# A change to a kernel

A Trainium2 kernel in Tile for eight cores. Each change is traced through the code before it is run; then its result is given, and at the end why.

## The inputs

From the reference program:

~~~python
kernel_name = 'mk_conv_seq_d1_conv_nchw512_be1c3b'
_drawn_inputs = setup_float32
def setup_float32(seed: int = 0):
    np.random.seed(seed)
    _w = jnp.asarray
    def _rec_inputs():
        import jax
        import jax.numpy as jnp
        _gk = jax.random.key(0)
        x = 7.22e-05 + 1 * jax.random.normal(jax.random.fold_in(_gk, 1), (16, 512, 32, 32), jnp.float32)
        return x
    x = _rec_inputs()
    def _L0_conv_setup():
        import jax, jax.numpy as jnp
        import numpy as np
        EPS_W = 0.0001
        EPS_PIX = 1e-08
        B_CONTRIB = 0.3
        def normalize_weight(w, eps=EPS_W):
            O = w.shape[0]
            fan_in = w.size // O
            wf = w.reshape(O, fan_in)
            n = jnp.linalg.norm(wf, axis=1, keepdims=True)
            alpha = np.float32(np.sqrt(1.0 / fan_in, dtype=np.float32))
            return (wf / (eps + alpha * n)).reshape(w.shape)
        def pixnorm(x, eps=EPS_PIX):
            return x / jnp.sqrt(jnp.mean(x * x, axis=-1, keepdims=True) + eps)
        key = jax.random.key(0)
        k1, k2, k3 = jax.random.split(key, 3)
        B, C, H, W = (16, 512, 32, 32)
        x = jax.random.normal(k1, (B, C, H, W), dtype=jnp.float32)
        w_proj = jax.random.normal(k2, (3 * C, C, 1, 1), dtype=jnp.float32)
        w_out = jax.random.normal(k3, (C, C, 1, 1), dtype=jnp.float32)
        return {'x': x, 'w_proj': w_proj, 'w_out': w_out}
    _L0_conv_all = _L0_conv_setup()
    _L0_conv_in = {k: v for k, v in _L0_conv_all.items() if k in ('w_proj', 'w_out', )}
    del _L0_conv_all
    return {
        "x": x,
        "L0_conv_w_proj": _L0_conv_in["w_proj"],
        "L0_conv_w_out": _L0_conv_in["w_out"],
    }
def setup_float32(seed=0):
    import zlib
    import numpy as np
    out = dict(_drawn_inputs(seed))
    spreads = {}
    factors = {}
    for name, (base, spread) in spreads.items():
        noise = np.random.default_rng([zlib.crc32(name.encode()), seed]).standard_normal(out[name].shape)
        drawn = base * np.exp(spread * noise) if base else spread * noise
        out[name] = jnp.asarray(drawn.astype(out[name].dtype))
    for name, factor in factors.items():
        out[name] = (out[name] * factor).astype(out[name].dtype)
    return out
def setup_inputs():
    return {k: jnp.asarray(v).astype(jnp.bfloat16) for k, v in setup_float32(0).items()}
~~~

## The kernel

This version passes the check below.

~~~python
import heapq
import math
from collections import deque
from concourse import mybir, bass
from concourse.libnrt import PhysicalAddress, get_dma_mask_from_physical, logical_to_physical_core_id
from concourse.masks import make_identity
BF = mybir.dt.bfloat16
F32 = mybir.dt.float32
ACT = mybir.ActivationFunctionType
ALU = mybir.AluOpType
ET = mybir.EngineType
AX = mybir.AxisListType
NB, CT, NP, NQ, N = 2, 4, 4, 4, 1024
WIN, NST, NMM = 2, 2, 4
EPS_W, EPS_PIX, B_C = 1e-4, 1e-8, 0.3
A_C = 1.0 - B_C
DIV = math.sqrt(A_C * A_C + B_C * B_C)
def input_shard_spec():
    return {"x": (("core_a", "core_b", "hbm"), None, None, None)}
def kernel(tc, ins, outs):
    nc = tc.nc
    x, wp, wo, out = ins["x"], ins["L0_conv_w_proj"], ins["L0_conv_w_out"], outs[0]
    PE, V, S, G = nc.tensor, nc.vector, nc.scalar, nc.gpsimd
    xv = x[:, :, :, :].rearrange("b (t p) h w -> b p t (h w)", p=128)
    ov = out[:, :, :, :].rearrange("b (t p) h w -> b t p (h w)", p=128)
    wpv = wp[:, :, :, :].rearrange("(p e t d) c u v -> e d p t (c u v)", p=NP, e=2, t=3, d=64)
    wov = wo[:, :, :, :].rearrange("(t p) c u v -> p t (c u v)", p=128)
    events = [(0, 0, 4, 0, 512), (0, 0, 4, 512, 512), (1, 0, 4, 0, 512), (1, 0, 4, 512, 256),
              (1, 0, 2, 768, 256), (1, 2, 2, 768, 256)]
    from contextlib import ExitStack
    with ExitStack() as es:
        pool = lambda name, bufs, **k: es.enter_context(tc.tile_pool(name=name, bufs=bufs, **k))
        cp = pool("const", 1)
        dp = pool("dram", 1, space=bass.MemoryType.DRAM)
        wk = pool("work", 3)
        qkp = pool("qk", 4)
        ppool = pool("probs", 5)
        ps_s = pool("ps_s", NST, space=bass.MemoryType.PSUM)
        ps_m = pool("ps_m", NMM, space=bass.MemoryType.PSUM)
        land = [dp.tile([7, nt, 128, nf], BF, name=f"land{i}") for i, (b, t0, nt, f0, nf) in enumerate(events)]
        ys = [cp.tile([128, nt, nf], BF, name=f"y{i}") for i, (b, t0, nt, f0, nf) in enumerate(events)]
        cc = es.enter_context(tc.collective(
            replica_groups=[list(range(8))], shared_outs=[l[:] for l in land], sems=len(events)))
        es.enter_context(tc.manual_schedule(engines={ET.PE, ET.Pool, ET.DVE, ET.Activation}))
        wr = cp.tile([128, NP, 3, 512], BF, name="wr")
        wor = cp.tile([128, CT, 512], BF, name="wor")
        xs = [cp.tile([128, CT, N], BF, name=f"x{b}") for b in range(NB)]
        for e, q in ((0, nc.sync), (1, nc.scalar)):
            q.dma_start(out=wr[e * 64:e * 64 + 64, 0], in_=wpv[e][:, 0])
        for f, q in ((0, nc.sync), (512, nc.scalar)):
            q.dma_start(out=xs[0][:, :, f:f + 512], in_=xv[0][:, :, f:f + 512])
        for p in range(1, NP):
            for e in range(2):
                nc.sync.dma_start(out=wr[e * 64:e * 64 + 64, p], in_=wpv[e][:, p])
        nc.sync.dma_start(out=wor[:], in_=wov)
        nc.sync.dma_start(out=xs[1][:], in_=xv[1])
        ident = cp.tile([128, 128], BF, name="ident")
        make_identity(nc, ident[:])
        epsc = cp.tile([128, 1], F32, name="epsc")
        G.memset(epsc[:], EPS_PIX)
        S.preload_act_table_set("natural_log_exp_and_others")
        ev, seq, free = [], [0], dict(PE=0.0, ACT=0.0, DVE=0.0, POOL=0.0)
        done, mm, nm = {}, [0.0] * NMM, [0]
        def push(t, chain):
            if chain:
                seq[0] += 1
                heapq.heappush(ev, (t, seq[0], chain))
        def drain_events(t):
            while ev and ev[0][0] <= t:
                t0, _, chain = heapq.heappop(ev)
                opts, mark = chain[0]
                if isinstance(opts, (int, float)):
                    e = t0 + opts
                else:
                    eng, dur, emit = min(opts, key=lambda o: max(t0, free[o[0]]) + o[1])
                    e = free[eng] = max(t0, free[eng]) + dur
                    emit()
                if mark is not None:
                    mark(e)
                push(e + 60, chain[1:])
        def dn(*name):
            return lambda e: done.__setitem__(name, e + 100)
        def fr(*name):
            k = nm[0] % NMM
            nm[0] += 1
            mm[k] = 1e17
            def mark(e):
                mm[k] = e + 60
                if name:
                    done[name] = e + 100
            return mark
        wnorm = cp.tile([128, 16], F32, name="wnorm")
        wscale = cp.tile([128, 16], F32, name="wscale")
        wT = [cp.tile([128, CT, 384], BF, name=f"wT{p}") for p in range(NP)]
        woT = [cp.tile([128, CT, 128], BF, name=f"woT{c}") for c in range(CT)]
        def w_prep(srcs, col, mul, names, t0):
            n, left, ws_ = len(srcs), [len(srcs)], wscale[:, col:col + len(srcs)]
            def square(i, act):
                sq = wk.tile([128, 512], BF, name="wsq")
                acc = wnorm[:, col + i:col + i + 1]
                if act:
                    S.activation(sq[:], srcs[i], ACT.Square, accum_out=acc)
                else:
                    V.scalar_tensor_tensor(out=sq[:], in0=srcs[i], scalar=1.0, in1=srcs[i], op0=ALU.mult, op1=ALU.mult,
                                           accum_out=acc)
            def root():
                S.activation(ws_, wnorm[:, col:col + n], ACT.Ln)
                S.activation(ws_, ws_, ACT.Exp, scale=0.5)
            def inv():
                V.tensor_scalar(ws_, ws_, EPS_W * math.sqrt(512.0), 1.0 / mul, op0=ALU.add, op1=ALU.mult)
                V.reciprocal(ws_, ws_)
            def scale(i):
                scaled[names[i]] = wk.tile([128, 512], BF, name="ws", bufs=6)
                V.tensor_scalar(scaled[names[i]][:], srcs[i], wscale[:, col + i:col + i + 1], None, op0=ALU.mult)
            def last(e):
                left[0] -= 1
                if not left[0]:
                    push(e + 60, [([("ACT", 200, root)], None), ([("DVE", 200, inv)], None)] +
                         [([("DVE", 260, lambda i=i: scale(i))], dn("s", *names[i])) for i in range(n)])
            for i in range(n):
                push(t0, [([("ACT", 620, lambda i=i: square(i, True)), ("DVE", 600, lambda i=i: square(i, False))], last)])
        scaled = {}
        def w_transpose(name, dst):
            pt = ps_m.tile([128, CT, 128], BF, name="pt", tag="mm")
            for c in range(CT):
                PE.transpose(pt[:, c, :], scaled[name][:, c * 128:c * 128 + 128], ident[:])
            return [([("DVE", 331, lambda: V.tensor_copy(dst, pt[:]))], fr(*name))]
        qkv = {}
        def qkv_proj(b, p, t):
            if t == 0:
                d = dict(
                    raw=wk.tile([128, 8, 384], BF, name="raw"), ve=qkp.tile([128, 8, 2, 65], BF, name="ve"),
                    qkT=qkp.tile([128, 2, N], BF, name="qkT"), ms=wk.tile([128, 8, 6], F32, name="ms"),
                    r=wk.tile([128, 8, 6], BF, name="r"), qkn=wk.tile([128, 8, 256], BF, name="qkn"))
                qkv[b, p] = d
                G.memset(d["ve"][:, :, :, 64:65], 1.0)
            d = qkv[b, p]
            raw, ms, r = d["raw"], d["ms"], d["r"]
            pm = ps_m.tile([128, 384], F32, name="pm", tag="mm")
            for c in range(CT):
                PE.matmul(pm[:], xs[b][:, c, t * 128:t * 128 + 128], wT[p][:, c, :], start=c == 0, stop=c == CT - 1)
            chain = [([("DVE", 465, lambda: V.tensor_copy(raw[:, t, :], pm[:])),
                       ("ACT", 500, lambda: S.copy(raw[:, t, :], pm[:]))], fr())]
            if t % 2:
                two = raw[:, t - 1:t + 1, :]
                sq = [None]
                def square(act):
                    sq[0] = wk.tile([128, 2, 384], BF, name="sq")
                    if act:
                        S.activation(sq[0][:], two, ACT.Square)
                    else:
                        G.tensor_tensor(sq[0][:], two, two, op=ALU.mult)
                chain.append(([("ACT", 750, lambda: square(True)), ("POOL", 1600, lambda: square(False))], None))
                chain.append(([("DVE", 865, lambda: V.tensor_reduce(
                    ms[:, t - 1:t + 1, :], sq[0][:].rearrange("p t (s d) -> p t s d", d=64), axis=AX.X, op=ALU.add))],
                    dn("R", b, p, t)))
            if t % 4 == 3:
                hs = slice(t - 3, t + 1)
                rw = raw[:, hs, :].rearrange("p t (s d) -> p t s d", d=64)
                def root():
                    ln = wk.tile([128, 4, 6], F32, name="ln")
                    S.activation(ln[:], ms[:, hs, :], ACT.Ln, bias=epsc[:, 0:1], scale=1.0 / 64)
                    S.activation(r[:, hs, :], ln[:], ACT.Exp, scale=-0.5)
                def qk_(eng):
                    eng.tensor_tensor(d["qkn"][:, hs, :].rearrange("p t (s d) -> p t s d", d=64), rw[:, :, 0:4, :],
                                      r[:, hs, 0:4].unsqueeze(3).to_broadcast([128, 4, 4, 64]), op=ALU.mult)
                def v_():
                    G.tensor_tensor(d["ve"][:, hs, :, 0:64], rw[:, :, 4:6, :],
                                    r[:, hs, 4:6].unsqueeze(3).to_broadcast([128, 4, 2, 64]), op=ALU.mult)
                chain.append(([("ACT", 400, root)], None))
                chain.append(([("POOL", 1900, lambda: qk_(G)), ("DVE", 1140, lambda: qk_(V))], dn("A", b, p, t)))
                chain.append(([("POOL", 1000, v_)], dn("V", b, p, t // 4)))
            return chain
        def qkv_transpose(b, p, h):
            d = qkv[b, p]
            pt = ps_m.tile([128, 2, 512], BF, name="pt", tag="mm")
            for s_ in range(2):
                for i in range(4):
                    PE.transpose(pt[:, s_, i * 128:i * 128 + 128], d["qkn"][:, h * 4 + i, s_ * 128:s_ * 128 + 128], ident[:])
            return [([("DVE", 600, lambda: V.tensor_copy(d["qkT"][:, :, h * 512:h * 512 + 512], pt[:])),
                  ("ACT", 960, lambda: S.copy(d["qkT"][:, :, h * 512:h * 512 + 512], pt[:]))], fr("T", b, p, h))]
        probs = {}
        def scores(u, jj):
            b, p, q = u
            if jj == 0:
                probs[u] = ppool.tile([128, 4, 2, 2, 256], BF, name="P")
            qkT = qkv[b, p]["qkT"]
            st = ps_s.tile([128, 2, 2, 256], F32, name="st")
            for k in range(2):
                j = 2 * jj + k
                for e in range(2):
                    sl = slice(e * 64, e * 64 + 64)
                    PE.matmul(st[:, e, k, :], qkT[sl, 1, j * 128:j * 128 + 128], qkT[sl, 0, q * 256:q * 256 + 256],
                              start=True, stop=True)
            return st
        def exps(u, jj, st):
            S.activation(probs[u][:, jj], st[:], ACT.Exp, scale=0.125)
        oall, oT = {}, {}
        def av(u):
            b, p, q = u
            P, ve = probs[u], qkv[b, p]["ve"]
            po = ps_m.tile([128, 2, 2, 65], F32, name="po", tag="mm")
            for e in range(2):
                for i in range(2):
                    for j in range(8):
                        PE.matmul(po[:, i, e, :], P[:, j // 2, e, j % 2, i * 128:i * 128 + 128], ve[:, j, e, :],
                                  start=j == 0, stop=j == 7)
            def norm():
                oall[u] = wk.tile([128, 2, 2, 64], BF, name="oall")
                rl = wk.tile([128, 2, 2], F32, name="rl")
                V.reciprocal(rl[:], po[:, :, :, 64])
                V.tensor_tensor(oall[u][:], po[:, :, :, 0:64], rl[:].unsqueeze(3).to_broadcast([128, 2, 2, 64]), op=ALU.mult)
            return [([("DVE", 450, norm)], fr("AV", u))]
        def o_transpose(u):
            b, p, q = u
            if (b, q) not in oT:
                oT[b, q] = cp.tile([128, NP, 256], BF, name=f"oT{b}_{q}")
            pt = ps_m.tile([128, 256], BF, name="pt", tag="mm")
            for i in range(2):
                PE.transpose(pt[:, i * 128:i * 128 + 128], oall[u][:, i].rearrange("p e d -> p (e d)"), ident[:])
            return [([("DVE", 200, lambda: V.tensor_copy(oT[b, q][:, p, :], pt[:])),
                  ("ACT", 350, lambda: S.copy(oT[b, q][:, p, :], pt[:]))], fr("OT", u))]
        def out_proj(b, q, ch):
            pm = ps_m.tile([128, 2, 256], F32, name="pm", tag="mm")
            for c in range(2):
                for p in range(NP):
                    PE.matmul(pm[:, c, :], woT[2 * ch + c][:, p, :], oT[b, q][:, p, :], start=p == 0, stop=p == NP - 1)
            for n, (eb, t0, nt, f0, nf) in enumerate(events):
                if eb == b and t0 <= 2 * ch < t0 + nt and f0 <= q * 256 < f0 + nf:
                    break
            dst = ys[n][:, 2 * ch - t0:2 * ch - t0 + 2, q * 256 - f0:q * 256 - f0 + 256]
            def res():
                V.scalar_tensor_tensor(out=dst, in0=xs[b][:, 2 * ch:2 * ch + 2, q * 256:q * 256 + 256], scalar=A_C / DIV,
                                       in1=pm[:], op0=ALU.mult, op1=ALU.add)
            chain = [([("DVE", 598, res)], fr("Y", b, q, ch))]
            if 2 * ch + 2 == t0 + nt and q * 256 + 256 == f0 + nf:
                chain.append(([("POOL", 500, lambda: send(n))], None))
                chain.append((10000 if n < 2 else 0, None))
                chain.append(([("POOL", 500, lambda: receive(n))], None))
            return chain
        first = [True]
        def send(n):
            b, t0, nt, f0, nf = events[n]
            y, ld, sem = ys[n], land[n], cc.sems[n]
            for arm in tc.SwitchCoreId([ET.Pool, ET.SP], n=128):
                r = arm.logical % 8
                if r == 0:
                    if first[0]:
                        cc.wait_entry_barrier(synchronizes=[ld[:]])
                    nc.sync.dma_start(out=ov[b, t0:t0 + nt, :, f0:f0 + nf].rearrange("t p f -> p t f"), in_=y[:])
                else:
                    pa = PhysicalAddress.from_phys(logical_to_physical_core_id(arm.logical - r, 0))
                    mask = get_dma_mask_from_physical(arm.pa.phys, pa.phys)
                    cc.remote_dma(ld[r - 1].rearrange("t p f -> p t f"), y[:], remote_sem=sem,
                                  pid=pa.pnc, routing_id=pa.rid, dma_engine_mask=mask)
            first[0] = False
        def receive(n):
            b, t0, nt, f0, nf = events[n]
            ld, sem = land[n], cc.sems[n]
            for arm in tc.SwitchCoreId([ET.Pool, ET.SP], n=128):
                if arm.logical % 8 == 0:
                    tot = 0
                    for rr in range(1, 8):
                        ph = logical_to_physical_core_id(arm.logical + rr, 0)
                        tot += get_dma_mask_from_physical(ph, arm.pa.phys).bit_count()
                    cc.wait_inc(sem, tot, acquire=[ld[:]])
                    for rr in range(1, 8):
                        nc.sync.dma_start(out=ov[2 * rr + b, t0:t0 + nt, :, f0:f0 + nf], in_=ld[rr - 1])
        units = [(0, p, q) for p in range(NP) for q in range(NQ)]
        units += [(1, p, q) for p in range(NP) for q in range(2)] + [(1, p, q) for q in range(2, NQ) for p in range(NP)]
        pos = {u: n for n, u in enumerate(units)}
        first_use = {}
        for n, (b, p, q) in enumerate(units):
            first_use.setdefault((b, p), n)
        work = []
        def add(urg, cost, needs, name, emit):
            work.append((urg, len(work), cost, needs, name, emit))
        for (b, p), n in first_use.items():
            if b == 0:
                for t in range(3):
                    add(n - 8.0, 264, [("s", "w", p, t)], ("w", p, t),
                        lambda p=p, t=t: w_transpose(("w", p, t), wT[p][:, :, t * 128:t * 128 + 128]))
            for t in range(8):
                add(n - 6 + 0.4 * t - 9 * (n == 0), 790, [("w", p, t) for t in range(3)], ("A", b, p, t),
                    lambda b=b, p=p, t=t: qkv_proj(b, p, t))
            for h in range(2):
                add(n - 2.5 - 9 * (n == 0), 528, [("A", b, p, 4 * h + 3)], ("T", b, p, h), lambda b=b, p=p, h=h: qkv_transpose(b, p, h))
        for c in range(CT):
            add(13, 264, [("s", "wo", c)], ("wo", c), lambda c=c: w_transpose(("wo", c), woT[c][:]))
        for n, u in enumerate(units):
            b, p, q = u
            add(n + 1.6, 1056, [("P", u), ("V", b, p, 0), ("V", b, p, 1)], ("AV", u), lambda u=u: av(u))
            add(n + 2.6, 132, [("AV", u)], ("OT", u), lambda u=u: o_transpose(u))
        for b in range(NB):
            for q in range(NQ):
                last = max(pos[b, p, q] for p in range(NP))
                for ch in range(2):
                    add(last + 3.2, 1050,
                        [("OT", (b, p, q)) for p in range(NP)] + [("wo", c) for c in range(2 * ch, 2 * ch + 2)],
                        ("Y", b, q, ch), lambda b=b, q=q, ch=ch: out_proj(b, q, ch))
        work.sort(key=lambda w: w[:2])
        st_free, ns = [0.0] * NST, 0
        tiles = deque((u, jj) for u in units for jj in range(4))
        for p, t0 in enumerate((3500.0, 9000.0, 22000.0, 40000.0)):
            w_prep([wr[:, p, t_, :] for t_ in range(3)], 3 * p, 1.0, [("w", p, t_) for t_ in range(3)], t0)
        w_prep([wor[:, c, :] for c in range(CT)], 12, B_C / DIV, [("wo", c) for c in range(CT)], 55000.0)
        t = 5000.0
        HOR, SLACK, BAL = 9.0, 1600.0, 10000.0
        while work or tiles:
            drain_events(t)
            cur = pos[tiles[0][0]] if tiles else 99
            def start(need):
                return max([done.get(z, 1e18) for z in need], default=0.0)
            def pick(t, cur):
                if mm[nm[0] % NMM] <= t:
                    for i, w in enumerate(work):
                        if w[0] > cur + HOR:
                            break
                        if start(w[3]) <= t:
                            return i
                return None
            if tiles:
                n, tl = 0, list(tiles)[:WIN]
                for i, (u, jj) in enumerate(tl):
                    b, p, q = u
                    need = [("T", b, p, 0), ("T", b, p, 1)]
                    if jj == 0 and pos[u] >= 5:
                        need.append(("AV", units[pos[u] - 5]))
                    if start(need) <= t and st_free[(ns + i) % NST] <= t + 108:
                        n += 1
                    else:
                        break
                hungry = free["ACT"] - t < SLACK
                rem = sum(w[2] for w in work) + (263 + 108) * len(tiles)
                want = min(len(tl), WIN if rem > 904 * len(tiles) + BAL else 1)
                if n >= want and (hungry or pick(t, cur) is None):
                    t += 108
                    sts = []
                    for i in range(n):
                        u, jj = tiles.popleft()
                        print("MODEL", 4, t, "S", u, jj, flush=True)
                        sts.append((u, jj, scores(u, jj)))
                        t += 263
                        s0 = max(free["ACT"], t + 150)
                        free["ACT"] = s0 + 904
                        st_free[ns % NST] = free["ACT"] + 100
                        ns += 1
                        if jj == 3:
                            done["P", u] = free["ACT"] + 150
                    for s_ in sts:
                        exps(*s_)
                    t += 108
                    continue
            best = pick(t, cur)
            if best is None:
                t += 25
                if t > 1e6:
                    raise RuntimeError(f"no work can start: {[w[4] for w in work[:8]]} {tiles}")
                continue
            urg, _, cost, needs, name, emit = work.pop(best)
            print("MODEL", dict(w=4, wo=4, A=4, T=8, AV=32, OT=2, Y=8)[name[0]], t, name, flush=True)
            t += cost
            push(t + 60, emit())
        drain_events(1e9)
~~~

## The check

Each version is built for the chip and then run in the instruction-level simulator with its race detector on. The run must end, and the outputs must be finite and agree with the reference within bounds. A version can fail by a data race, a semaphore race, a deadlock, NaN or inf, wrong values, a read of memory that it has not written, or a refusal by the build. The simulator fills memory that was never written with NaN and refuses most reads of bytes that still belong to an earlier tile. Tile gives a tile its slot at its first write; tiles of one tag take their slots in the order in which the code first writes them, while other ready work may be reordered; a deadlock over slots is found when the kernel is built.

## Change 1, to the kernel above

~~~diff
--- before.py
+++ after.py
@@ -25,7 +25,7 @@
     ov = out[:, :, :, :].rearrange("b (t p) h w -> b t p (h w)", p=128)
     wpv = wp[:, :, :, :].rearrange("(p e t d) c u v -> e d p t (c u v)", p=NP, e=2, t=3, d=64)
     wov = wo[:, :, :, :].rearrange("(t p) c u v -> p t (c u v)", p=128)
-    events = [(0, 0, 4, 0, 512), (0, 0, 4, 512, 512), (1, 0, 4, 0, 512), (1, 0, 4, 512, 256),
+    events = [(0, 0, 4, 0, 512), (0, 0, 4, 512, 512), (1, 0, 4, 0, 256), (1, 0, 4, 256, 256), (1, 0, 4, 512, 256),
               (1, 0, 2, 768, 256), (1, 2, 2, 768, 256)]
     from contextlib import ExitStack
     with ExitStack() as es:
@@ -33,7 +33,7 @@
         cp = pool("const", 1)
         dp = pool("dram", 1, space=bass.MemoryType.DRAM)
         wk = pool("work", 3)
-        qkp = pool("qk", 4)
+        qkp = pool("qk", 6)
         ppool = pool("probs", 5)
         ps_s = pool("ps_s", NST, space=bass.MemoryType.PSUM)
         ps_m = pool("ps_m", NMM, space=bass.MemoryType.PSUM)
@@ -235,7 +235,7 @@
             chain = [([("DVE", 598, res)], fr("Y", b, q, ch))]
             if 2 * ch + 2 == t0 + nt and q * 256 + 256 == f0 + nf:
                 chain.append(([("POOL", 500, lambda: send(n))], None))
-                chain.append((10000 if n < 2 else 0, None))
+                chain.append((10000 if n < 2 else 6000 if n < 5 else 0, None))
                 chain.append(([("POOL", 500, lambda: receive(n))], None))
             return chain
         first = [True]
@@ -267,7 +267,8 @@
                     for rr in range(1, 8):
                         nc.sync.dma_start(out=ov[2 * rr + b, t0:t0 + nt, :, f0:f0 + nf], in_=ld[rr - 1])
         units = [(0, p, q) for p in range(NP) for q in range(NQ)]
-        units += [(1, p, q) for p in range(NP) for q in range(2)] + [(1, p, q) for q in range(2, NQ) for p in range(NP)]
+        units = units[:12] + [(0, 3, 0), (0, 3, 1), (1, 0, 0), (0, 3, 2), (1, 1, 0), (0, 3, 3), (1, 0, 1), (1, 2, 0), (1, 3, 0)]
+        units += [(1, p, 1) for p in range(1, NP)] + [(1, p, q) for q in range(2, NQ) for p in range(NP)]
         pos = {u: n for n, u in enumerate(units)}
         first_use = {}
         for n, (b, p, q) in enumerate(units):
@@ -301,11 +302,11 @@
         work.sort(key=lambda w: w[:2])
         st_free, ns = [0.0] * NST, 0
         tiles = deque((u, jj) for u in units for jj in range(4))
-        for p, t0 in enumerate((3500.0, 9000.0, 22000.0, 40000.0)):
+        for p, t0 in enumerate((3500.0, 7000.0, 22000.0, 40000.0)):
             w_prep([wr[:, p, t_, :] for t_ in range(3)], 3 * p, 1.0, [("w", p, t_) for t_ in range(3)], t0)
         w_prep([wor[:, c, :] for c in range(CT)], 12, B_C / DIV, [("wo", c) for c in range(CT)], 55000.0)
         t = 5000.0
-        HOR, SLACK, BAL = 9.0, 1600.0, 10000.0
+        HOR, SLACK, BAL = 9.0, 1600.0, 5000.0
         while work or tiles:
             drain_events(t)
             cur = pos[tiles[0][0]] if tiles else 99
~~~

### Trace

1. The diff, hunk by hunk.
- `events`: six become seven. Old event 2 (b=1, columns 0..511) splits into 2 `(1,0,4,0,256)` and 3 `(1,0,4,256,256)`; old 3, 4, 5 become 4, 5, 6. Touches `land`, `ys`, `sems`.
- `qkp` bufs 4 to 6: tags `ve`, `qkT`.
- `chain.append((10000 if n < 2 else 6000 if n < 5 else 0, None))`: moves where `receive` of events 2, 3, 4 is emitted on Pool.
- `units`: b=1 units are interleaved with p=3 of b=0; touches `pos`, `first_use`, urgencies.
- Second `w_prep` start 9000 to 7000; `BAL` 10000 to 5000: emission order.

2. Events. Does every (b, q, ch) find its event and each event send once? q=0, b=1: `f0 <= q * 256 < f0 + nf` gives n=2; q=1 gives n=3; q=2 gives n=4; q=3 gives n=5 for ch=0, n=6 for ch=1. The trigger `2 * ch + 2 == t0 + nt and q * 256 + 256 == f0 + nf`: event 2 at ch=1, 4==4 and 256==256; event 3 at q=1, 512==256+256; event 4 at q=2, 768==512+256; event 5 at ch=0, 2==2 and 1024==1024; event 6 at ch=1. `dst` for event 3 is columns 0..255 of a [128,4,256] tile. Every `ys` byte is written by `res` before its send, since ch=0 precedes ch=1 in `work` with equal needs in practice. The outgoing slices tile the output exactly.

3. Semaphores. `sems=len(events)` yields seven, one per event, so no wait shares increments with another event. `receive(n)` waits for a total from seven peers; every core emits the same order, and the peers block on their own data and at the entry barrier. Can a delayed `receive(2)` on Pool stop a peer's send? Only the r==0 arm waits, and peers do not wait on core 0 except at the entry barrier. The barrier goes with the first send, event 0: out_proj(0,1,1) has urgency 13+3.2=16.2, ahead of event 1 at 17+3.2. How the barrier covers later `land` tiles lies in unprinted code; nothing there depends on the split.

4. Space, in bytes per partition.
- const: `ys` 16384, `wr` 12288, `wor` 4096, `xs` 16384, `ident` 256, `epsc` 32, `wnorm`+`wscale` 128, `wT` 12288, `woT` 4096, `oT` 16384; sum 82336.
- work: three times (wsq 1024, raw 6144, ms 192, r 96, qkn 4096, sq 1536, ln 96, oall 512, rl 32 = 13728) = 41184, plus `ws` 6144; sum 47328.
- qk: (2080+4096)*6 = 37056.
- probs: 8192*5 = 40960.
Total 207680. The Trainium skill's SBUF page leaves about 208 KiB on trn2 after the descriptor scratch. About 5,200 bytes remain, so it fits unless the builder holds more than that unseen. PSUM is unchanged: `ps_s` 2 of one bank... `st` is 2*2*256*4 = 4096 bytes, two banks, so 4 banks, plus four `mm` banks (largest tile 2048 bytes): eight.

5. Units. The list is 0..11 for p 0..2 of b=0; 12 (0,3,0), 13 (0,3,1), 14 (1,0,0), 15 (0,3,2), 16 (1,1,0), 17 (0,3,3), 18 (1,0,1), 19 (1,2,0), 20 (1,3,0), 21..23 (1,1..3,1), then q=2 at 24..27 and q=3 at 28..31. 32 distinct units, none missing. `probs` has five slots first written in `units` order, and the gate `("AV", units[pos[u] - 5])` follows `pos`, so slot reuse stays matched.

6. Slots of `ve`/`qkT`. First uses: (0,0) 0, (0,1) 4, (0,2) 8, (0,3) 12, (1,0) 14, (1,1) 16, (1,2) 19, (1,3) 20. The seventh projection takes the slot of (0,0), whose last reader is AV of unit 3; the eighth takes that of (0,1), last read by unit 7. Urgencies of the seventh and eighth are 13 and 14, eligible at `cur` 4 and 5. Can they be picked that early? Everything lower comes first whenever ready: four projections at 6.3 µs of PE time each plus scores at 371 or so per tile, so `cur` is well past 8. A slot wait there is on PE work already emitted. With four slots the interleave would have reused (0,0) at the fifth; six is ample.

7. Slots of `raw`, `ms`, `r`, `qkn` still number three. Is there a cycle? At `cur`=0 the limit is 9.0, so (1,0) t=0..2 (8.0, 8.4, 8.8) may start before w2 is ready near 25 µs. The order may be (0,0), (0,1), (1,0), (0,2). The fourth reuses (0,0), whose transposes (urgency -11.5) were long since issued. The fifth, (0,3), reuses (0,1), likewise finished.

8. The bad order would be (1,1) fifth and (0,3) sixth, if (0,3) then had to reuse the slot of (1,0): its urgency 6..8.8 puts it ahead of (1,0) t=6, 7 (10.4, 10.8) and T(1,0) (11.5). PE would wait on `mm` evacuations that wait for `raw`, a cycle. Does (1,1) t=0 (10.0) get picked before w3 is transposed, about 44 µs? PE work that precedes it, from about 7.5 µs: three full projections 19.0, six trips of (1,0) 4.7, transposes 3.2, weights 2.4, about 29.3 µs. Scores from about 18 µs add some 7 to 10 µs and AV 4 to 5. About 40 to 44 µs against 36.5 available, so (1,1) most likely starts after (0,3). The margin is estimated, not exact.

9. Suppose the sixth, (1,1), then had to reuse the slot of (1,0). A(1,1) t=0..3 is 10.0..11.2, and T(1,0) at 11.5 comes ahead of t=4 (11.6) and of T(1,1) at 13.5. `raw` of (1,1) would then wait for `v_` of (1,0), which needs (1,0) t=7 at 10.8; (1,1) t=0 and t=1 may precede it on PE. With four `mm` buffers, at most two (1,1) tiles sit unevacuated. The copy of (1,1) t=0 on DVE could stand ahead of the copy of (1,0) t=6, 7, which would be a cycle on DVE.

10. Correction to step 9: that needs (1,0) third, its slot the one that (1,1) has to take, and (1,1) t=0 picked ahead of (1,0) t=6 or t=7. If instead (0,2) is third, the slot belongs to a finished projection. Which holds depends on whether PE idles before w2 at about 25 µs: (0,0) and (0,1) projections 12.7, transposes 2.1, weights 1.6, scores and AV from 18 µs about 4, total 20.4 against 17.5 from 7.5 µs. So (0,2) likely gets its slot before (1,0) begins. The earlier start 7000 for p=1 removes idle time without creating it. The order is close, and a short `mm` stall or a late (0,1) transpose could let (1,0) in first.

11. `ws` with six slots: p2 reuses p0, p3 reuses p1, wo reuses p2 and one of p3; the w transposes (urgency up to 4) are issued first. w1 at 7000 changes no order among these. `ms` reads by `root` follow both reduces, since the square choice minimises a monotone finish time. `BAL` alters only pairs of score tiles; `st_free` still gates.

12. Weighing. Events, semaphores, units and space close; data order is Tile's. The one live fault is a slot cycle on the three-deep `raw`, to be feared if (1,0) becomes the third projection and (1,1) interleaves with it and has to take its slot. The riskiest new access is the `raw` write of (1,1); it closes if `w[0] > cur + HOR` and the PE load keep (1,0) behind (0,2). The forecast is a pass, with deadlock as the main alternative.

Verdict before the run: it passes the check (chance of passing: 62 in 100).

### Result

The version passed the check.

## Why change 1 passed

A near version deadlocked:

~~~text
concourse.bass_interp.DeadlockException: Deadlock detected!
Tile ve_1778 (needed by I-1783, InstMemset from kernel.py::136) is waiting for a slot of tag 've' (without tag= or offset=, a tile's tag is its name) of pool 'qk' (bufs=4); all of that tag's slots are held by ve_1229, ve_1615, ve_305, ve_967.
Tile st_1939 (needed by I-1940, InstMatmult from kernel.py::193) is waiting for a slot of tag 'st' (without tag= or offset=, a tile's tag is its name) of pool 'ps_s' (bufs=2); all of that tag's slots are held by st_1876, st_1881.
If the tiles on a line above must be live at the same time, raise bufs= for their tag or give some of them another tag.
[cut]
~~~

From that version to this one:

~~~diff
--- before.py
+++ after.py
@@ -34,5 +34,5 @@
         dp = pool("dram", 1, space=bass.MemoryType.DRAM)
         wk = pool("work", 3)
-        qkp = pool("qk", 4)
+        qkp = pool("qk", 6)
         ppool = pool("probs", 5)
         ps_s = pool("ps_s", NST, space=bass.MemoryType.PSUM)
~~~

The rule comes from the message: a `ve` tile waits while every slot of its tag is held. A slot comes free after its tile's last reader, here the `av` matmuls of that projection's last unit.

The code sorts projections by `n - 6 + 0.4 * t` and AV by `n + 1.6`. In the new `units`, (1,3) first appears at 20, so its memset is due at 14.0. The AV of (0,3,3), unit 17, is due at 18.6. With `bufs=4` the eighth projection reuses the fourth's place, so the ranking asks for the slot before its release. In the kernel before change 1, which also passed with `bufs=4`, these were 16.0 and 16.6: the same order, but much closer.

With `qkp = pool("qk", 6)` the seventh (13.0) and eighth (14.0) follow the first two, whose last AVs rank 4.6 and 8.6.

The near run shows the shortage: `ve_1778`, written by an InstMemset, waits while four tiles hold `bufs=4`. Which projection that is, the message does not say. The link to `st_1939` is likely this: the memset stalls the Pool queue, a later Pool square stalls the reduce on DVE, `root` then stalls ACT, and the exps behind it never free `st_1876` and `st_1881`.

On a chip. No chip run of this version is shown, and a pass in the simulator leaves that open.

The trace in hindsight. Step 6 decided it: it matched each late projection to the AV that frees its slot. It called six ample, but it did not work out that four would deadlock: reuse of (0,0) at the fifth projection, which it named, also held in the kernel before the change.

Step 2: "equal needs" is false. ch=0 needs ("wo", 0) and ("wo", 1); ch=1 needs ("wo", 2) and ("wo", 3).

Step 3: "Only the r==0 arm waits" is false as a Pool wait. `cc.wait_inc` executes nothing by default; the later `nc.sync` reads of `ld` wait.

Steps 8 to 10 and 12 rest on estimated times. The pass settles that no `raw` cycle and no space refusal arose in this build; the near message names `ve` and `st`. Step 3's barrier coverage rested on unprinted code.

To carry over. When a change to the unit order brings first uses forward in a kernel with lookahead, compare each new tile's allocation rank with the rank of the last reader of the tile whose slot it needs, for every tag of that pool.
